# A change to a kernel

A Trainium2 kernel in raw Bass. Each change is traced through the code before it is run; then its result is given, and at the end why.

## The inputs

From the reference program:

~~~python
kernel_name = 'mk_adj_ffn_d1_adj_256_90e4c5'
~~~

The reference program's inputs, by name, type and shape:

~~~text
x: float32 [4096, 256]
adj: float32 [4096, 4096]
L0_gnn_W: float32 [256, 256]
L0_gnn_a: float32 [512]
L0_ffn_Wr: float32 [256, 8]
L0_ffn_br: float32 [8]
L0_ffn_ln_g: float32 [8, 256]
L0_ffn_ln_b: float32 [8, 256]
L0_ffn_W1: float32 [8, 256, 1024]
L0_ffn_b1: float32 [8, 1024]
L0_ffn_W2: float32 [8, 1024, 256]
L0_ffn_b2: float32 [8, 256]
~~~

## The kernel

This version passes the check below. Parts that the changes do not touch are left out, as marked.

~~~python
from contextlib import ExitStack
import concourse.bass as bass
from concourse import mybir
ALU = mybir.AluOpType
ACT = mybir.ActivationFunctionType
F32 = mybir.dt.float32
F16 = mybir.dt.float16
BF16 = mybir.dt.bfloat16
U32 = mybir.dt.uint32
I32 = mybir.dt.int32
P = 128
SLOPE = 0.2
LN_EPS = 1e-5
MASKED = 1.0e15
LOSCALE = 1024.0
DUMP = 256
PSCALE = 1024.0
def build(nc, x, adj, gnn_w, gnn_a, w_r, b_r, ln_g, ln_b, w1, b1, w2, b2, out):
    N, D = x.shape
    E = w_r.shape[1]
    HID = w1.shape[2]
    T = N // P
    KD = D // P
    HC = HID // P
    G = 4
    GJ = T // G
    GW = GJ * P
    HALF = N // 2
    S = 2
    R = S * P
    REGION = N + R
    ROW = D + 4
    RB = 4
    NBATCH = T // RB
    RING = 2 * RB
    XRING = 6
    CHUNKS = 4
    CW = KD * HID // 2
    GS = G - 1
    TS = GS * GJ
    XC = 8
    TC = T // XC
    NB = 2 * N // R
    FT = NB + E - 1
    NSEG = 2 * E
    XR = 4
    assert D == 256 and HID == 1024 and E == 8 and CW == 1024 and T % 4 == 0 and NB % XR == 0
    rows_dram = nc.dram_tensor("rows_dram", [E * REGION, ROW], F32, kind="Internal").ap()
    wsplit_dram = nc.dram_tensor("wsplit_dram", [E * CHUNKS, P, 2 * CW], F16, kind="Internal").ap()
# ... lines 50 to 54 left out
    with ExitStack() as ctx:
        def sb(name, shape, dt, stack=ctx):
            return stack.enter_context(nc.sbuf_tensor(name, shape, dt))
        def sem(name):
            return ctx.enter_context(nc.semaphore(name))
        def row_like(buffer, start, width):
            return buffer[:, start:start + width]
        tp = [ctx.enter_context(nc.psum_tensor(f"tp{u}", [P, GW], F32)) for u in range(2)]
        acc = [ctx.enter_context(nc.psum_tensor(f"acc{u}", [P, 2 * D], F32)) for u in range(2)]
        xt_ps = ctx.enter_context(nc.psum_tensor("xt_ps", [P, 512], F32))
        rt_ps = ctx.enter_context(nc.psum_tensor("rt_ps", [P, 512], F32))
# ... lines 66 to 84 left out
        wh32 = sb("wh32", [P, GJ, D], F32, front)
        pt_hi = [sb(f"pt_hi{g}", [P, GW], F16, front) for g in range(GS)]
        pt_lo = [sb(f"pt_lo{g}", [P, GW], F16, front) for g in range(GS)]
        pt32 = sb("pt32", [P, GW], F32, front)
        x_late = sb("x_late", [P, N], F32, front)
        wsp = [sb(f"wsp{q}", [P, 2 * CW], F16, front) for q in range(CHUNKS)]
        xnt_b = sb("xnt_b", [P, 2 * D], F32, front)
        xnt = [row_like(xnt_b, u * D, D) for u in range(2)]
# ... lines 93 to 201 left out
        s_t = sem("p_transposed")
        s_hi = sem("p_hi_done")
        s_lo = sem("p_lo_done")
        s_av = sem("av_done")
        s_x1 = sem("x1_step")
# ... lines 207 to 209 left out
        s_xlp = sem("xl_t_in_psum")
        s_xlt = sem("xl_t_in_sbuf")
        s_nb = sem("row_shift_done")
        s_g2 = sem("logit_scale_done")
# ... lines 214 to 225 left out
        s_wc = [sem(f"w_chunk_hi_loaded{q}") for q in range(CHUNKS)]
        s_wsp = sem("w_chunk_split")
        s_wst = [sem(f"w_chunk_stored{q}") for q in range(CHUNKS)]
        s_tab = sem("table_done")
        s_tail_in = sem("tail_rows_done")
# ... lines 231 to 252 left out
        def chain(eng, sem_, base):
            n = [0]
            def link(ins):
                n[0] += 1
                ins.then_inc(sem_, 1)
                eng.wait_ge(sem_, base + n[0])
            return link, n
        X1 = 4
        TOP = 4
        def halves(t):
            return S if not isinstance(t, int) or t < NB else 1
        def total(t, each):
            return each * S * t if not isinstance(t, int) or t <= NB else each * (S * NB + t - NB)
        def after(o, k, more):
            return XR * o + k + more, (k + more) % XR, o + (k + more) // XR
        def tiles(eng, body):
            for t in range(XR):
                body(t // XR, t % XR)
            with eng.Fori(1, NB // XR - 1) as o:
                for k in range(XR):
                    body(o, k)
            for t in range(NB - XR, FT):
                body(t // XR, t % XR)
        def apart(eng):
            eng.sem_inc(s_apart, 1)
        def within(i, first, last):
            return not isinstance(i, int) or first <= i <= last
        TO = T // 2
        def chunks(chunk):
            for c in range(XC + 1):
                chunk(c, c * TC)
        def in_batch(b):
            return 0 <= b < NBATCH
        def x_tile(i):
            return x_early[:, i, :] if i < T // 2 else x_rest[:, i - T // 2, :]
        @block.sync
        def _(sp):
            for c in range(XC):
                dst = x_early if c < XC // 2 else x_rest
                at = (c % (XC // 2)) * TC
                sp.dma_start(dst[:, at:at + TC, :], x_view[:, c * TC:(c + 1) * TC, :]).then_inc(s_x[c], 16)
                if c == 0:
                    sp.dma_start(wcat[:, :, 0:D], gnn_w.rearrange("(k p) n -> p k n", p=P)).then_inc(s_par, 16)
                    sp.dma_start(a_rep[:, :, :],
                                 gnn_a.rearrange("(o k d) -> o k d", o=1, k=2).broadcast_to([P, 2, D])).then_inc(s_par, 16)
            def load_adj(i, h):
                sp.dma_start(adj_sb[:, h * HALF:(h + 1) * HALF], adj_tiles[i, :, h * HALF:(h + 1) * HALF]).then_inc(s_adj[h], 16)
            def load_w(e, q):
                src = w1_view[e, q] if q < 2 else w2_view[e, q - 2]
                dst = wf[q]
                if q >= 2:
                    dst = dst.rearrange("p (c d) -> p c d", d=D)
                sp.dma_start(dst, src).then_inc(s_wf[q], 16)
            def store_w(e, q):
                sp.wait_ge(s_wsp, CHUNKS * e + q + 1)
                sp.dma_start(wsplit_dram[CHUNKS * e + q], wsp[q][:, :]).then_inc(s_wst[q], 16)
            load_adj(0, 0)
            load_adj(0, 1)
            with nc.allow_non_contiguous_dma(reason="one column for each partition"):
                sp.dma_start(g_cols[:, :, :], ln_g.rearrange("e (k p) -> p e k", p=P)).then_inc(s_par2, 16)
                sp.dma_start(b_cols[:, :, :], ln_b.rearrange("e (k p) -> p e k", p=P)).then_inc(s_par2, 16)
                sp.dma_start(b1_cols[:, :, :], b1.rearrange("e (c p) -> p e c", p=P)).then_inc(s_par2, 16)
            sp.dma_start(w_r_sb[:, :, :], w_r.rearrange("(k p) e -> p k e", p=P)).then_inc(s_par2, 16)
            sp.dma_start(b_r_rep[:, :], b_r.rearrange("(o e) -> o e", o=1).broadcast_to([P, E])).then_inc(s_par2, 16)
            def store_x1(n):
                sp.wait_ge(s_x1, X1 * n + 3)
                sp.dma_start(out_view[:, n, :], x1[n % XRING][:, :]).then_inc(s_out, 16)
            def load_x1(n):
                if n >= XRING:
                    sp.wait_ge(s_row, n - XRING + 1)
                    sp.wait_ge(s_out, 16 * (n - XRING + 2))
                sp.dma_start(x1[n % XRING][:, :], x_view[:, n, :]).then_inc(s_xr[n % XRING], 16)
            def tile_step(i):
                e, q = i // CHUNKS, i % CHUNKS
                if i >= CHUNKS:
                    store_x1(i - CHUNKS)
                if i + 1 < T:
                    for h in range(2):
                        sp.wait_ge(s_mk[h], i + 1)
                        load_adj(i + 1, h)
                if e > 0:
                    store_w(e - 1, q)
                load_w(e, q)
                load_x1(i)
            sp.wait_ge(s_pc, 8)
            sp.dma_start(out[N:N + R, :].rearrange("(s p) d -> p s d", p=P),
                         zrow[:, 0:S * D].rearrange("p (s d) -> p s d", s=S)).then_inc(s_out, 16)
            sp.wait_ge(s_xnt_ps, T)
            for i in range(T):
                tile_step(i)
                if i == CHUNKS:
                    sp.dma_start(b2_rep[:, :], b2.rearrange("(o e) d -> o (e d)", o=1).broadcast_to([P, E * D])).then_inc(s_b2, 16)
            for q in range(CHUNKS):
                store_w(E - 1, q)
            def load_chunk(j):
                sp.dma_start(w_sb[:, j * 2 * CW:(j + 1) * 2 * CW], wsplit_dram[j]).then_inc(s_we[j // CHUNKS], 16)
            for h in range(2):
                sp.wait_ge(s_mk[h], T)
            for q in range(CHUNKS):
                sp.wait_ge(s_wst[q], 16 * E)
                load_chunk(q)
            sp.wait_ge(s_b, T)
            for q in range(CHUNKS):
                load_chunk(CHUNKS + q)
            for n in range(T - CHUNKS, T):
                store_x1(n)
            sp.wait_ge(s_tail_in, 1)
            for k in range(0, E, 2):
                row = sp.value_load(tail_row[0:1, k:k + 1], min_val=0, max_val=E * REGION - R)
                sp.dma_start(rows_dram[bass.ds(row, R), :].rearrange("(s p) d -> p s d", p=P),
                             zrow[:, :].rearrange("p (s d) -> p s d", s=S)).then_inc(s_tail, 16)
            sp.wait_ge(s_tail, 16 * E)
            for r in range(RING):
                sp.wait_ge(s_sc[r], 32 * T // RING)
            sp.wait_ge(s_av, G * T)
            sp.wait_ge(s_tab, 1)
            for r in range(XR):
                sp.wait_ge(s_xs[r], 16)
            for e in range(E):
                sp.wait_ge(s_we[e], 16 * CHUNKS)
                sp.sem_inc(s_wr, CHUNKS)
                if 0 < e < E - 1:
                    for q in range(CHUNKS):
                        load_chunk(CHUNKS * (e + 1) + q)
            sp.wait_ge(s_ysc, total(FT, 16))
        @block.gpsimd
        def _(pool):
# ... lines 380 to 408 left out
            def cast_w(e, q):
                if e > 0:
                    pool.wait_ge(s_wst[q], 16 * e)
                src = w1_view[e, q] if q < 2 else w2_view[e, q - 2]
                dst = wsp[q][:, 0:CW]
                if q >= 2:
                    dst = dst.rearrange("p (c d) -> p c d", d=D)
                pool.dma_start(dst, src).then_inc(s_wc[q], 16)
            def w_rest(e, q):
                pool.wait_ge(s_wf[q], 16 * e + 16)
                pool.wait_ge(s_wc[q], 16 * e + 16)
                pool.tensor_tensor(wf[q], wf[q], wsp[q][:, 0:CW], ALU.subtract).then_inc(s_wp, 1)
            def row_scales(b):
                m = mv[b % 2]
                r = rs[b % 2]
                pool.wait_ge(s_mv1, RB * b + RB)
                pool.tensor_scalar(va[:, 0:RB], m[:, :, 1], 1.0 + LN_EPS, LN_EPS * LN_EPS, ALU.mult, ALU.add).then_inc(s_ve, 1)
                pool.tensor_scalar(va[:, RB:2 * RB], m[:, :, 1], 1.0, LN_EPS, ALU.mult, ALU.add).then_inc(s_ve, 1)
                pool.wait_ge(s_ve, 2 * b + 2)
                pool.tensor_tensor(r[:, :], va[:, :], half_neg[:, 0:2 * RB], ALU.pow).then_inc(s_r1, 1)
                pool.wait_ge(s_r1, b + 1)
                pool.tensor_tensor(mr[:, :], m[:, :, 0], r[:, 0:RB], ALU.mult).then_inc(s_mr, 1)
                pool.tensor_tensor(gs[:, :], va[:, 0:RB], r[:, 0:RB], ALU.mult).then_inc(s_mr, 1)
                pool.wait_ge(s_mr, 2 * b + 1)
                pool.tensor_scalar(nb[b % 2][:, :], mr[:, :], -1.0, 0.0, ALU.mult, ALU.add).then_inc(s_nb, 1)
                pool.wait_ge(s_mr, 2 * b + 2)
                pool.tensor_tensor(g2[b % 2][:, :], gs[:, :], r[:, RB:2 * RB], ALU.mult).then_inc(s_g2, 1)
            def gates(b):
                at = RB * (b % 2)
                row = rows[:, at:at + RB, :]
                pool.wait_ge(s_ge, b + 1)
                pool.tensor_scalar(both[:, :], exp_gap[:, :], 1.0, 1.0, ALU.mult, ALU.add).then_inc(s_gt, 1)
                pool.tensor_copy(row[:, :, D], dest[:, RB * b:RB * b + RB]).then_inc(s_meta, 1)
                pool.wait_ge(s_gt, 4 * b + 1)
                pool.tensor_tensor(first[:, :], both[:, :], neg_one[:, :], ALU.pow).then_inc(s_gt, 1)
                pool.wait_ge(s_top2, TOP * b + 3)
                pool.tensor_scalar(row[:, :, D + 3], idxf[:, :, 0], 1.0, 1.0, ALU.mult, ALU.add).then_inc(s_meta, 1)
                pool.wait_ge(s_gt, 4 * b + 2)
                pool.tensor_tensor(row[:, :, D + 1], exp_gap[:, :], first[:, :], ALU.mult).then_inc(s_gt, 1)
                pool.wait_ge(s_gt, 4 * b + 3)
                pool.tensor_tensor(row[:, :, D + 2], first[:, :], row[:, :, D + 1], ALU.subtract).then_inc(s_gt, 1)
            def scatter_rows(b, k):
                pool.wait_ge(s_slot, b + 1)
                pool.wait_ge(s_meta, 2 * b + 2)
                pool.wait_ge(s_gt, 4 * b + 4)
                for c in range(2):
                    pool.indirect_dma_start(
                        out=rows_dram[:, :], out_offset=bass.IndirectOffsetOnAxis(ap=slot[b % 2][:, k, c:c + 1], axis=0),
                        in_=rows[:, RB * (b % 2) + k, :], in_offset=None).then_inc(s_sc[RB * (b % 2) + k], 16)
            def attend(i):
                b, q = i // RB - 2, i % RB
                if in_batch(b):
                    if q == 0:
                        gates(b)
                    scatter_rows(b, q)
                if q == 0 and in_batch(b + 1):
                    row_scales(b + 1)
                if i + 1 < T:
                    w_rest((i + 1) // CHUNKS, (i + 1) % CHUNKS)
                if i + 2 < T:
                    cast_w((i + 2) // CHUNKS, (i + 2) % CHUNKS)
            cast_w(0, 0)
            cast_w(0, 1)
            w_rest(0, 0)
            for i in range(T + RB):
                attend(i)
            gates(NBATCH - 1)
            for k in range(RB):
                scatter_rows(NBATCH - 1, k)
            for r in range(RING):
                pool.wait_ge(s_sc[r], 32 * T // RING)
            for q in range(CHUNKS):
                pool.wait_ge(s_wst[q], 16 * E)
            pool.wait_ge(s_av, G * T)
            pool.wait_ge(s_tab, 1)
            pool.iota(dump[:, :], [[P, S]], base=N, channel_multiplier=1,
                      allow_small_or_imprecise_dtypes=True).then_inc(s_du, 1)
            pool.wait_ge(s_du, 1)
            def index(t, r, o):
                e = pool.value_load(table_e[0:1, bass.ds(t, 1)], min_val=0, max_val=E - 1)
                pool.wait_ge(s_xs[r], 16 * o + 16)
                apart(pool)
                ns = halves(t)
                for s in range(ns):
                    pool.tensor_scalar(dz[:, s:s + 1], xs[r][:, s, D + 3:D + 4], 0.0, dump[:, s:s + 1], ALU.is_equal,
                                       ALU.mult).then_inc(s_dz, 1)
                pool.tensor_copy(expert[:, :], iota_e1[:, bass.ds(e, 1)]).then_inc(s_ex, 1)
                pool.wait_ge(s_dz, total(t + 1, 1))
                apart(pool)
                for s in range(ns):
                    pool.tensor_scalar(yidx[r][:, s:s + 1], xs[r][:, s, D:D + 1], 1.0, dz[:, s:s + 1], ALU.mult,
                                       ALU.add).then_inc(s_yi, 1)
                pool.wait_ge(s_ex, t + 1)
                apart(pool)
                for s in range(ns):
# ... lines 504 to 508 left out
            def scatter_y(t, r):
                pool.wait_ge(s_yi, total(t + 1, 1))
                pool.wait_ge(s_y, t + 1)
                if within(t, 1, FT):
                    pool.wait_ge(s_ysc, total(t, 16))
                apart(pool)
                for s in range(halves(t)):
                    pool.indirect_dma_start(
                        out=out[:, :], out_offset=bass.IndirectOffsetOnAxis(ap=yidx[r][:, s:s + 1], axis=0),
                        in_=y_sb[r % 2][:, s, :], in_offset=None, compute_op=ALU.add).then_inc(s_ysc, 16)
            def ffn(o, k):
                if within(XR * o + k, 0, FT - 3):
                    index(*after(o, k, 2))
                scatter_y(XR * o + k, k)
# ... lines 523 to 527 left out
        def _(pe):
            pe.wait_ge(s_pc, 8)
            def project_t(i, k4):
                u = k4 % 2
                pe.wait_ge(s_xn, i + 1)
                if within(i, 2, T):
                    pe.wait_ge(s_xnt, i - 1)
                for k in range(KD):
                    m = pe.transpose(tp[u][:, k * P:(k + 1) * P], xn4[k4][:, k * P:(k + 1) * P], ident[:, :])
                m.then_inc(s_xnt_ps, 1)
            def project(i, u):
                pe.wait_ge(s_xnt, i + 1)
                if within(i, 2, T):
                    pe.wait_ge(s_whl, i - 1)
                    pe.wait_ge(s_tr, 2 * i - 2)
                for k in range(KD):
                    pe.matmul(tp[u][:, 512:512 + D + 2], xnt[u][:, k * P:(k + 1) * P], wcat[:, k, :],
                              start=(k == 0), stop=(k == KD - 1))
                for k in range(KD):
                    m = pe.matmul(acc[u][:, 0:P], wa_rep[:, k, :], xnt[u][:, k * P:(k + 1) * P],
                                  start=(k == 0), stop=(k == KD - 1))
                m.then_inc(s_wh, 1)
            def first_steps(c, start):
                for k in range(min(TC, T + 2 - start)):
                    first_step(start + k, k)
            def first_step(i, k):
                u = k % 2
                if within(i, 0, T - 1):
                    project_t(i, k)
                if isinstance(i, int) and i == 1:
                    pe.wait_ge(s_wa, 1)
                if within(i, 1, T):
                    project(i - 1, 1 - u)
            chunks(first_steps)
            def p_transpose(i, u, g):
                if g % 2 == 0:
                    pe.wait_ge(s_e[g // 2], i + 1)
                if g == 1:
                    if within(i, 1, T):
                        pe.wait_ge(s_hi, G * i)
                elif g > 1 or within(i, 1, T):
                    pe.wait_ge(s_lo, GS * i + max(g - 1, 0))
                for c in range(GJ):
                    m = pe.transpose(tp[g % 2][:, c * P:(c + 1) * P], sc[u][:, (GJ * g + c) * P:(GJ * g + c + 1) * P], ident[:, :])
                m.then_inc(s_t, 1)
            def av(i, u, g):
                o = acc[u][:, 0:D]
                if g < GS:
                    pe.wait_ge(s_lo, GS * i + g + 1)
                else:
                    pe.wait_ge(s_hi, G * i + G)
                if g == 0 and within(i, 2, T):
                    pe.wait_ge(s_x1, X1 * (i - 2) + 3)
                for c in range(GJ):
                    j = GJ * g + c
                    cols = slice(c * P, (c + 1) * P)
                    if g < GS:
                        pe.matmul(o, pt_hi[g][:, cols], wh[:, j, 0, :], start=(j == 0), stop=False)
                        pe.matmul(o, pt_hi[g][:, cols], wh[:, j, 1, :], start=False, stop=False)
                        m = pe.matmul(o, pt_lo[g][:, cols], wh[:, j, 0, :], start=False, stop=False)
                    else:
                        m = pe.matmul(o, pt32[:, cols], wh32[:, c, :], start=False, stop=(c == GJ - 1))
                m.then_inc(s_av, 1)
            def router_t(b, h):
                pe.wait_ge(s_row, RB * b + 2 * h + 2)
                for j in range(2):
                    for k in range(KD):
                        m = pe.transpose(xt_ps[:, (j * KD + k) * P:(j * KD + k + 1) * P],
                                         rows[:, RB * (b % 2) + 2 * h + j, k * P:(k + 1) * P], ident[:, :])
                m.then_inc(s_xlp, 1)
            def router_mm(b, h):
                pe.wait_ge(s_xlt, 2 * b + h + 1)
                if b > 0:
                    pe.wait_ge(s_slot, b)
                for j in range(2):
                    o = rt_ps[:, (2 * h + j) * E:(2 * h + j + 1) * E]
                    for k in range(KD):
                        m = pe.matmul(o, xnt_b[:, (j * KD + k) * P:(j * KD + k + 1) * P], w_r_sb[:, k, :], start=(k == 0),
                                      stop=(k == KD - 1))
                m.then_inc(s_lg, 1)
            def router_pos(b):
                pe.wait_ge(s_oh, b + 1)
                for k in range(RB):
                    o = rt_ps[:, 64 + k * E:64 + (k + 1) * E]
                    pe.matmul(o, tri[:, :], oh[:, k, :], start=True, stop=(k == 0))
                    for j in range(k):
                        pe.matmul(o, ones[:, :], oh[:, j, :], start=False, stop=(j == k - 1))
                for k in range(RB):
                    m = pe.matmul(rt_ps[:, 64 + RB * E:64 + RB * E + E], ones[:, :], oh[:, k, :], start=(k == 0), stop=(k == RB - 1))
                m.then_inc(s_pos, 1)
            def attend(i):
                u, b, q = i % 2, i // RB - 1, i % RB
                now = i < T
                if now:
                    p_transpose(i, u, 0)
                    p_transpose(i, u, 1)
                if 1 <= i <= T:
                    av(i - 1, 1 - u, 3)
                if in_batch(b) and q in (1, 2):
                    router_t(b, q - 1)
                if now:
                    av(i, u, 0)
                if in_batch(b) and q in (1, 2):
                    router_mm(b, q - 1)
                if in_batch(b) and q == 3:
                    router_pos(b)
                if now:
                    p_transpose(i, u, 2)
                    av(i, u, 1)
                    p_transpose(i, u, 3)
                    av(i, u, 2)
            pe.wait_ge(s_whl, T)
            for i in range(T + RB):
                attend(i)
            def ffn_t(t, r, o):
                pe.wait_ge(s_xs[r], 16 * o + 16)
                if within(t, 1, FT):
                    pe.wait_ge(s_xg, t)
                ns = halves(t)
                for k in range(KD):
                    for s in range(ns):
                        m = pe.transpose(xt_ps[:, (k * ns + s) * P:(k * ns + s + 1) * P], xs[r][:, s, k * P:(k + 1) * P],
                                         ident[:, :])
                m.then_inc(s_xtp, 1)
            def expert_of(t):
                return pe.value_load(table_e[0:1, bass.ds(t, 1)], min_val=0, max_val=E - 1)
            def up(t):
                e = expert_of(t)
                pe.wait_ge(s_wr, e * CHUNKS + CHUNKS)
                pe.wait_ge(s_xh, t + 1)
                rt = halves(t) * P
                for c in range(HC):
                    if c % (HC // 2) == 0 and within(t, 1, FT):
                        pe.wait_ge(s_ge1, 2 * t - 1 + c // (HC // 2))
                    o = tp[c // 4][:, (c % 4) * rt:(c % 4 + 1) * rt]
                    for k in range(KD):
                        at = e * (CHUNKS * 2 * CW) + k * 2 * CW + c * P
                        w_hi = w_sb[:, bass.ds(at, P)]
                        w_lo = w_sb[:, bass.ds(at + CW, P)]
                        cols = slice(k * rt, (k + 1) * rt)
                        pe.matmul(o, w_hi, x_hi[:, cols], start=(k == 0), stop=False)
# ... lines 669 to 694 left out
            def ffn(o, k):
                t = XR * o + k
                if within(t, 0, FT - 2):
                    up(t + 1)
                if within(t, 0, FT - 3):
                    ffn_t(*after(o, k, 2))
                down(t, k % 2)
            tiles(pe, ffn)
        @block.scalar
        def _(act):
            def mask(n, u, h):
                act.wait_ge(s_adj[h], 16 * (n + 1))
                if within(n, 2, T):
                    act.wait_ge(s_b, n - 1)
                cols = slice(h * HALF, (h + 1) * HALF)
                act.activation(bias_sb[u][:, cols], adj_sb[:, cols], ACT.Relu, bias=big[:, 0:1], scale=-3.0e38).then_inc(s_mk[h], 1)
            def first_steps(c, start):
                if XC - 2 <= c < XC:
                    mask(0, 0, c - XC + 2)
                for k in range(min(TC, T + 2 - start)):
                    first_step(start + k, k % 2)
# ... lines 716 to 730 left out
            chunks(first_steps)
            def exps(n, u, h):
                if h == 0:
                    act.wait_ge(s_b, n + 1)
                cols = slice(h * HALF, (h + 1) * HALF)
                act.activation(sc[u][:, cols], sc[u][:, cols], ACT.Exp, bias=mn[u][:, 0:1], scale=-1.0,
                               accum_out=rsum[u][:, h:h + 1]).then_inc(s_e[h], 1)
            def p_hi(i, g):
                act.wait_ge(s_t, G * i + g + 1)
                if within(i, 1, T):
                    act.wait_ge(s_av, G * i + g - 3)
                dst = pt_hi[g] if g < GS else pt32
                act.activation(dst[:, :], tp[g % 2][:, :], ACT.Copy, scale=PSCALE).then_inc(s_hi, 1)
            def normalise(b, k):
                act.wait_ge(s_nb, b + 1)
                if b > 1:
                    act.wait_ge(s_sc[RB * (b % 2) + k], 32 * (b // 2))
                at = RB * (b % 2) + k
                act.activation(rows[:, at, 0:D], x1[(RB * b + k) % XRING][:, :], ACT.Identity, bias=nb[b % 2][:, k:k + 1],
                               scale=rs[b % 2][:, k:k + 1]).then_inc(s_row, 1)
            def gate_exp(b):
                act.wait_ge(s_top, b + 1)
                if b > 0:
                    act.wait_ge(s_gt, 4 * b)
                act.activation(exp_gap[:, :], gap_l[:, :], ACT.Exp).then_inc(s_ge, 1)
            def w_scaled(n):
                q = n % CHUNKS
                act.wait_ge(s_wp, n + 1)
                act.activation(wsp[q][:, CW:2 * CW], wf[q], ACT.Copy, scale=LOSCALE).then_inc(s_wsp, 1)
            def router(b, h):
                act.wait_ge(s_xlp, 2 * b + h + 1)
                if b + h > 0:
                    act.wait_ge(s_lg, 2 * b + h)
                act.activation(xnt_b[:, :], xt_ps[:, :], ACT.Copy).then_inc(s_xlt, 1)
            def attend(i):
                u, b, q = i % 2, i // RB - 1, i % RB
                now = i < T
                ahead = i + 2 < T
                if now:
                    p_hi(i, 0)
                    p_hi(i, 1)
                if ahead:
                    mask(i + 2, u, 0)
                if in_batch(b) and q in (1, 2):
                    router(b, q - 1)
                if in_batch(b) and q == 3:
                    gate_exp(b)
                if ahead:
                    mask(i + 2, u, 1)
                if now:
                    p_hi(i, 2)
                if i + 1 < T:
                    exps(i + 1, 1 - u, 0)
                if now:
                    p_hi(i, 3)
                if i + 1 < T:
                    exps(i + 1, 1 - u, 1)
                if now:
                    w_scaled(i)
                if in_batch(b) and q == 0:
                    for k in range(RB):
                        normalise(b, k)
            mask(1, 1, 0)
            mask(1, 1, 1)
            exps(0, 0, 0)
            exps(0, 0, 1)
            for i in range(T + RB):
                attend(i)
            act.wait_ge(s_tail_in, 1)
            for k in range(1, E, 2):
                row = act.value_load(tail_row[0:1, k:k + 1], min_val=0, max_val=E * REGION - R)
                act.dma_start(rows_dram[bass.ds(row, R), :].rearrange("(s p) d -> p s d", p=P),
                              zrow[:, :].rearrange("p (s d) -> p s d", s=S)).then_inc(s_tail, 16)
            def load_x(t, r, o):
                if within(t, XR, FT):
                    act.wait_ge(s_xtp, t - XR + 1)
                    act.wait_ge(s_wt, t - XR + 1)
                row = act.value_load(table_row[0:1, bass.ds(t, 1)], min_val=0, max_val=E * REGION - R)
                ns = halves(t)
                act.dma_start(xs[r][:, 0:ns, :],
                              rows_dram[bass.ds(row, ns * P), :].rearrange("(s p) d -> p s d", p=P)).then_inc(s_xs[r], 16)
            def expert_of(t):
                return act.value_load(table_e[0:1, bass.ds(t, 1)], min_val=0, max_val=E - 1)
            def scaled(t):
                e = expert_of(t)
                act.wait_ge(s_xtp, t + 1)
                if within(t, 1, FT):
                    act.wait_ge(s_xh, t)
                rt = halves(t) * P
                for k in range(KD):
                    ins = act.activation(xg[:, k * rt:(k + 1) * rt], xt_ps[:, k * rt:(k + 1) * rt], ACT.Identity,
                                         bias=b_cols[:, bass.ds(e, 1), k], scale=g_cols[:, bass.ds(e, 1), k])
                ins.then_inc(s_xg, 1)
            def gelu(t, half):
                e = expert_of(t)
                act.wait_ge(s_g1, 2 * t + 1 + half)
                if half == 0 and within(t, 1, FT):
                    act.wait_ge(s_hh, t)
                rt = halves(t) * P
                for c in range(half * HC // 2, (half + 1) * HC // 2):
                    ins = act.activation(hf[:, c * rt:(c + 1) * rt], tp[half][:, (c % 4) * rt:(c % 4 + 1) * rt], ACT.Gelu,
                                         bias=b1_cols[:, bass.ds(e, 1), c])
                ins.then_inc(s_ge1, 1)
# ... lines 834 to 836 left out
            for q in range(CHUNKS):
                act.wait_ge(s_wst[q], 16 * E)
            act.wait_ge(s_tail, 16 * E)
            act.wait_ge(s_av, G * T)
# ... lines 841 to 846 left out
            def ffn(o, k):
                t = XR * o + k
                if within(t, 0, FT - 2):
                    gelu(t + 1, 0)
                if within(t, 0, FT - 3):
                    scaled(t + 2)
                if within(t, 0, FT - 2):
                    gelu(t + 1, 1)
                if within(t, 0, FT - XR - 1):
                    load_x(*after(o, k, XR))
            tiles(act, ffn)
        @block.vector
        def _(dve):
            link, n = chain(dve, s_ds, 0)
            link(dve.memset(big[:, :], MASKED))
            def project_a():
                dve.wait_ge(s_par, 16 * 2)
                dve.wait_ge(s_pc, 8)
                for k in range(KD):
                    for h in range(2):
                        ins = dve.tensor_tensor_reduce(wjunk[k][:, h * D:(h + 1) * D], wcat[:, k, 0:D], a_rep[:, h, :], 1.0, 0.0,
                                                       ALU.mult, ALU.add, wcat[:, k, D + h:D + h + 1])
                link(ins)
                for k in range(KD):
                    ins = dve.tensor_scalar(wa_rep[:, k, :], ones[:, :], wcat[:, k, D + 1:D + 2], None, ALU.mult)
                ins.then_inc(s_wa, 1)
            def stats(i):
                dve.bn_stats(bst[:, i, :], x_tile(i)).then_inc(s_st, 1)
# ... lines 875 to 888 left out
            def normalise(i, k):
                if within(i, TC, T):
                    dve.wait_ge(s_xnt_ps, i - TC + 1)
                dve.tensor_scalar(xn4[k][:, :], x_tile(i), mean[:, i:i + 1], rstd[:, i:i + 1],
                                  ALU.subtract, ALU.mult).then_inc(s_xn, 1)
            def first_steps(c, start):
                more = c + 1 < XC
                for k in range(min(TC, T + 2 - start)):
                    if k == 0 and more:
                        moments(c + 1)
                    if k == 2 and more:
                        dve.wait_ge(s_rstd, c + 2)
                        dve.wait_ge(s_mean, c + 2)
# ... lines 902 to 907 left out
            def first_step(i, k):
                if within(i, 0, T - 3):
                    normalise(i + 2, (k + 2) % TC)
                if within(i, 2, T + 1):
                    n, u = i - 2, k % 2
                    dve.wait_ge(s_whh, n + 1)
                    ins = dve.tensor_copy(s_col[:, n:n + 1], tp[u][:, 512 + D:512 + D + 1])
                    if n < TS:
                        ins = dve.tensor_tensor(wh[:, n, 1, :], tp[u][:, 512:512 + D], wh[:, n, 0, :], ALU.subtract)
                    ins.then_inc(s_whl, 1)
# ... lines 918 to 937 left out
            def scores(n, u, h):
                if within(n, 2, T):
                    dve.wait_ge(s_t, G * (n - 2) + 2 * h + 2)
                cols = slice(h * HALF, (h + 1) * HALF)
                dve.scalar_tensor_tensor(out=sc[u][:, cols], in0=t_row[:, cols], scalar=s_col8[:, bass.ds(n, 1)],
                                         in1=t2_row[:, cols], op0=ALU.add, op1=ALU.min).then_inc(s_c, 1)
            def masked(n, u):
                dve.wait_ge(s_c, 2 * n + 2)
                dve.wait_ge(s_dg, n + 1)
                apart(dve)
                dve.tensor_tensor_reduce(sc[u][:, :], sc[u][:, :], bias_sb[u][:, :], 1.0, 3.0e38,
                                         ALU.add, ALU.min, mn[u][:, 0:1]).then_inc(s_b, 1)
            def diagonal(n, u):
                for h in range(2):
                    dve.wait_ge(s_mk[h], n + 1)
                diag = bias_sb[u][:, n * P:(n + 1) * P]
                dve.tensor_tensor(diag, diag, off_diag[:, :], ALU.mult).then_inc(s_dg, 1)
            def p_lo(i, g):
                dve.wait_ge(s_hi, G * i + g + 1)
                dve.scalar_tensor_tensor(out=pt_lo[g][:, :], in0=tp[g % 2][:, :], scalar=PSCALE, in1=pt_hi[g][:, :],
                                         op0=ALU.mult, op1=ALU.subtract).then_inc(s_lo, 1)
            def row_sum(n, u):
                dve.wait_ge(s_e[1], n + 1)
                dve.tensor_scalar(rinv[:, 0:1], rsum[u][:, 0:1], rsum[u][:, 1:2], PSCALE, ALU.add, ALU.mult).then_inc(s_x1, 1)
            def row_reciprocal(n):
                dve.wait_ge(s_x1, X1 * n + 1)
                dve.reciprocal(rinv[:, 1:2], rinv[:, 0:1]).then_inc(s_x1, 1)
            def add_attention(n, u):
                x = x1[n % XRING]
                dve.wait_ge(s_av, G * n + G)
                dve.wait_ge(s_x1, X1 * n + 2)
                dve.wait_ge(s_xr[n % XRING], 16 * (n // XRING + 1))
                dve.scalar_tensor_tensor(out=x[:, :], in0=acc[u][:, 0:D], scalar=rinv[:, 1:2], in1=x[:, :],
                                         op0=ALU.mult, op1=ALU.add).then_inc(s_x1, 1)
            def stats1(n):
                dve.wait_ge(s_x1, X1 * n + 3)
                dve.bn_stats(bs1[:, :], x1[n % XRING][:, :]).then_inc(s_x1, 1)
            def moments1(n):
                b = n // RB
                dve.wait_ge(s_x1, X1 * n + 4)
                if b > 1:
                    dve.wait_ge(s_nb, b - 1)
                dve.bn_aggr(mv[b % 2][:, n % RB, :], bs1[:, :]).then_inc(s_mv1, 1)
            def each(col, width):
                return col.rearrange("p (k a) -> p k a", a=1).broadcast_to([P, RB, width])
            def every(row):
                return row.rearrange("p (a e) -> p a e", a=1).broadcast_to([P, RB, E])
            def logits(b):
                dve.wait_ge(s_lg, 2 * b + 2)
                dve.wait_ge(s_g2, b + 1)
                dve.tensor_tensor(lg[:, :, :], rt_ps[:, 0:RB * E].rearrange("p (k e) -> p k e", e=E), each(g2[b % 2][:, :], E),
                                  ALU.mult).then_inc(s_lgm, 1)
                dve.wait_ge(s_lgm, 2 * b + 1)
                dve.tensor_tensor(lg[:, :, :], lg[:, :, :], every(b_r_rep[:, :]), ALU.add).then_inc(s_lgm, 1)
            def largest(b):
                dve.wait_ge(s_lgm, 2 * b + 2)
                for k in range(RB):
                    ins = dve.max(top8[:, k, :], lg[:, k, :])
                ins.then_inc(s_top2, 1)
            def experts(b):
                dve.wait_ge(s_top2, TOP * b + 1)
                for k in range(RB):
                    ins = dve.max_index(idx8[:, k, :], top8[:, k, :], lg[:, k, :])
                ins.then_inc(s_top2, 1)
            def keep_top(b):
                if b > 0:
                    dve.wait_ge(s_ge, b)
                    dve.wait_ge(s_meta, 2 * b)
                dve.tensor_tensor(gap_l[:, :], top8[:, :, 1], top8[:, :, 0], ALU.subtract).then_inc(s_top, 1)
                dve.wait_ge(s_top2, TOP * b + 2)
                dve.tensor_copy(idxf[:, :, :], idx8[:, :, 0:2]).then_inc(s_top2, 1)
            def one_hots(b):
                dve.wait_ge(s_top2, TOP * b + 3)
                dve.tensor_tensor(oh1[:, :, :], every(iota_e[:, :]), idxf[:, :, 0:1].broadcast_to([P, RB, E]), ALU.is_equal)
                dve.tensor_tensor(oh2[:, :, :], every(iota_e[:, :]), idxf[:, :, 1:2].broadcast_to([P, RB, E]),
                                  ALU.is_equal).then_inc(s_top2, 1)
                dve.wait_ge(s_top2, TOP * b + 4)
                dve.tensor_tensor(oh[:, :, :], oh1[:, :, :], oh2[:, :, :], ALU.add).then_inc(s_oh, 1)
            def choose_rows(b):
                dve.wait_ge(s_pos, b + 1)
                dve.tensor_tensor(posb[:, :, :], rt_ps[:, 64:64 + RB * E].rearrange("p (k e) -> p k e", e=E), every(count[:, :]),
                                  ALU.add).then_inc(s_next, 1)
                dve.wait_ge(s_next, 3 * b + 1)
                dve.tensor_tensor(count[:, :], rt_ps[:, 64 + RB * E:64 + RB * E + E], count[:, :], ALU.add)
                dve.tensor_tensor(junk[0][:, :, :], oh1[:, :, :], posb[:, :, :], ALU.mult)
                dve.tensor_tensor(junk[1][:, :, :], oh2[:, :, :], posb[:, :, :], ALU.mult).then_inc(s_next, 1)
                dve.wait_ge(s_next, 3 * b + 2)
                for c in range(2):
                    ins = dve.tensor_reduce(slotf[:, :, c], junk[c][:, :, :], mybir.AxisListType.X, ALU.add)
                ins.then_inc(s_next, 1)
                dve.wait_ge(s_next, 3 * b + 3)
                if b > 1:
                    for k in range(RB):
                        dve.wait_ge(s_sc[RB * (b % 2) + k], 32 * (b // 2))
                dve.tensor_copy(slot[b % 2][:, :, :], slotf[:, :, :]).then_inc(s_slot, 1)
            def attend(i):
                u = i % 2
                v = 1 - u
                now, ahead, behind = i < T, i + 1 < T, 1 <= i <= T
                b, q = i // RB - 1, i % RB
                here = in_batch(b)
                if behind:
                    row_sum(i - 1, v)
                if ahead:
                    diagonal(i + 1, v)
                if behind:
                    row_reciprocal(i - 1)
                if now:
                    p_lo(i, 0)
                    p_lo(i, 1)
                if ahead:
                    masked(i + 1, v)
                if behind:
                    add_attention(i - 1, v)
                    stats1(i - 1)
                if here and q == 2:
                    logits(b)
                if behind:
                    moments1(i - 1)
                if here and q == 2:
                    largest(b)
                if now:
                    p_lo(i, 2)
                if here and q == 2:
                    experts(b)
                if i + 2 < T:
                    scores(i + 2, u, 0)
                if here and q == 2:
                    keep_top(b)
                    one_hots(b)
                if here and q == 3:
                    choose_rows(b)
                if i + 2 < T:
                    scores(i + 2, u, 1)
            diagonal(0, 0)
            for h in range(2):
                scores(0, 0, h)
            masked(0, 0)
            for h in range(2):
                scores(1, 1, h)
            for i in range(T + RB):
                attend(i)
            dve.wait_ge(s_slot, NBATCH)
            dve.tensor_copy(tail_row[0:1, :], count[0:1, :]).then_inc(s_tail_in, 1)
            dve.wait_ge(s_t, G * T)
            link, n = chain(dve, s_ds, base)
            cnt, half, pair_n, odd, all_odd, end2, twice = (small[0:1, k * E:(k + 1) * E] for k in range(7))
            size, cum, one, jump_n = (small[0:1, (8 + 2 * k) * E:(10 + 2 * k) * E] for k in range(4))
            as_int = twice.bitcast(I32)
            link(dve.scalar_tensor_tensor(out=cnt, in0=iota_e[0:1, :], scalar=-float(REGION), in1=count[0:1, :], op0=ALU.mult, op1=ALU.add))
            link(dve.tensor_scalar(as_int, cnt, P / 2 - 0.5, 1.0 / P, ALU.add, ALU.mult))
            link(dve.tensor_copy(half, as_int))
            link(dve.tensor_scalar(as_int, half, -0.5, 0.5, ALU.add, ALU.mult))
            link(dve.tensor_copy(pair_n, as_int))
            link(dve.scalar_tensor_tensor(out=odd, in0=pair_n, scalar=-2.0, in1=half, op0=ALU.mult, op1=ALU.add))
            link(dve.tensor_reduce(all_odd[:, 0:1], odd, mybir.AxisListType.X, ALU.min))
            link(dve.tensor_tensor(pair_n[:, E - 1:E], pair_n[:, E - 1:E], all_odd[:, 0:1], ALU.add))
            link(dve.tensor_tensor(odd[:, E - 1:E], odd[:, E - 1:E], all_odd[:, 0:1], ALU.subtract))
            dve.tensor_scalar(size[:, 0:E], pair_n, 2.0, None, ALU.mult)
            dve.tensor_copy(size[:, E:NSEG], odd)
            link(dve.memset(one, 1.0))
            link(dve.tensor_tensor_scan(cum, one, size, 0.0, ALU.mult, ALU.add))
            dve.tensor_scalar(jump_n[:, 0:E], pair_n, -float(R), float(REGION), ALU.mult, ALU.add)
            dve.tensor_scalar(jump_n[:, E:NSEG], odd, -float(P), float(REGION), ALU.mult, ALU.add)
            link(dve.tensor_tensor(end2[:, 0:E - 1], pair_n[:, 1:E], pair_n[:, 0:E - 1], ALU.subtract))
            dve.tensor_tensor(end2[:, E - 1:E], pair_n[:, 0:1], cnt[:, 0:1], ALU.bypass)
            link(dve.tensor_scalar(end2[:, 0:E - 1], end2[:, 0:E - 1], float(R), None, ALU.mult))
            link(dve.tensor_tensor(jump_n[:, E:NSEG - 1], jump_n[:, E:NSEG - 1], end2[:, 0:E - 1], ALU.add))
            link(dve.tensor_scalar(end2[:, E - 1:E], end2[:, E - 1:E], float(R), -float(E * REGION), ALU.mult, ALU.add))
            link(dve.tensor_tensor(jump_n[:, E - 1:E], jump_n[:, E - 1:E], end2[:, E - 1:E], ALU.add))
            ended, jump = (tb[0:1, k * NSEG * FT:(k + 1) * NSEG * FT].rearrange("o (k t) -> o k t", k=NSEG) for k in range(2))
            ex, row, past, place, late = (tb[0:1, (2 * NSEG + k) * FT:(2 * NSEG + k + 1) * FT] for k in range(5))
            pairs = cum[:, E - 1:E]
# ... lines 1111 to 1132 left out
            for q in range(CHUNKS):
                dve.wait_ge(s_wst[q], 16 * E)
            def split_x(t):
                dve.wait_ge(s_xg, t + 1)
                if within(t, 1, FT):
                    dve.wait_ge(s_g1, 2 * t)
                cols = slice(0, halves(t) * KD * P)
                dve.tensor_copy(x_hi[:, cols], xg[:, cols]).then_inc(s_xc, 1)
                dve.tensor_scalar(x_down[:, cols], xg[:, cols], 1.0 / LOSCALE, None, ALU.mult).then_inc(s_xc, 1)
                dve.wait_ge(s_xc, 2 * t + 2)
                dve.tensor_tensor(x_lo[:, cols], xg[:, cols], x_hi[:, cols], ALU.subtract).then_inc(s_xh, 1)
            def split_h(t, u):
                dve.wait_ge(s_ge1, 2 * t + 2)
                if within(t, 2, FT):
                    dve.wait_ge(s_down, t - 1)
                cols = slice(0, halves(t) * HC * P)
                dve.tensor_copy(h_hi[u][:, cols], hf[:, cols]).then_inc(s_hc, 1)
                dve.wait_ge(s_hc, t + 1)
                dve.tensor_tensor(h_lo[u][:, cols], hf[:, cols], h_hi[u][:, cols], ALU.subtract).then_inc(s_hh, 1)
# ... lines 1152 to 1173 left out
            def ffn(o, k):
                t = XR * o + k
                if within(t, 0, FT - 3):
                    split_x(t + 2)
                if within(t, 0, FT - 2):
                    split_h(t + 1, (k + 1) % 2)
                result(t, k)
            tiles(dve, ffn)
_INS = ["x", "adj", "L0_gnn_W", "L0_gnn_a", "L0_ffn_Wr", "L0_ffn_br", "L0_ffn_ln_g", "L0_ffn_ln_b",
        "L0_ffn_W1", "L0_ffn_b1", "L0_ffn_W2", "L0_ffn_b2"]
def kernel(**inputs):
# ... lines 1185 to 1190 left out
    for name in _INS:
        a = _np.ascontiguousarray(inputs[name])
        arrays[f"in_{name}"] = a
        args.append(nc.dram_tensor(f"in_{name}", a.shape, _mybir.dt.from_np(a.dtype), kind="ExternalInput").ap())
    n, d = inputs["x"].shape
    args.append(nc.dram_tensor("out_0", (n + DUMP, d), _mybir.dt.float32, kind="ExternalOutput").ap())
# ... lines 1197 to 1200 left out
~~~

## The check

Each version is built for the chip and then run in the instruction-level simulator with its race detector on. The run must end, and the outputs must be finite and agree with the reference within bounds. A version can fail by a data race, a semaphore race, a deadlock, NaN or inf, wrong values, a read of memory that it has not written, or a refusal by the build. The simulator fills memory that was never written with NaN and refuses most reads of bytes that still belong to an earlier tile. The race detector takes semaphore waits and drains, with what follows from them, as order. Queue order serves between TensorE's matmuls and transposes, except in the row-tile case below; on another engine it does not order a compute instruction's write after an earlier compute instruction's read, whatever the distance. It also counts as data races, when nothing orders them, two engines on one PSUM bank and 32-partition quadrant, reads included; two matmuls from different row tiles of one tiling mode into one bank and quadrant; and two Pool instructions in which different Q7 cores both read or both write the same 16 partitions, the cores being counted from each operand's start partition. A wait on an engine's compute instruction covers its earlier compute instructions. Most reads of SBUF or PSUM bytes last written under another tensor's name are refused, padding included.

## Change 1, to the kernel above

~~~diff
--- before.py
+++ after.py
@@ -303,9 +303,9 @@
                 if q >= 2:
                     dst = dst.rearrange("p (c d) -> p c d", d=D)
                 sp.dma_start(dst, src).then_inc(s_wf[q], 16)
-            def store_w(e, q):
-                sp.wait_ge(s_wsp, CHUNKS * e + q + 1)
-                sp.dma_start(wsplit_dram[CHUNKS * e + q], wsp[q][:, :]).then_inc(s_wst[q], 16)
+            def store_w(j):
+                sp.wait_ge(s_wsp, j + 1)
+                sp.dma_start(wsplit_dram[j], wsp[j % CHUNKS][:, :]).then_inc(s_wst[j % CHUNKS], 16)
             load_adj(0, 0)
             load_adj(0, 1)
             with nc.allow_non_contiguous_dma(reason="one column for each partition"):
@@ -330,8 +330,8 @@
                     for h in range(2):
                         sp.wait_ge(s_mk[h], i + 1)
                         load_adj(i + 1, h)
-                if e > 0:
-                    store_w(e - 1, q)
+                if i >= 3:
+                    store_w(i - 3)
                 load_w(e, q)
                 load_x1(i)
             sp.wait_ge(s_pc, 8)
@@ -342,8 +342,8 @@
                 tile_step(i)
                 if i == CHUNKS:
                     sp.dma_start(b2_rep[:, :], b2.rearrange("(o e) d -> o (e d)", o=1).broadcast_to([P, E * D])).then_inc(s_b2, 16)
-            for q in range(CHUNKS):
-                store_w(E - 1, q)
+            for j in range(T - 3, T):
+                store_w(j)
             def load_chunk(j):
                 sp.dma_start(w_sb[:, j * 2 * CW:(j + 1) * 2 * CW], wsplit_dram[j]).then_inc(s_we[j // CHUNKS], 16)
             for h in range(2):
@@ -456,15 +456,15 @@
                         out=rows_dram[:, :], out_offset=bass.IndirectOffsetOnAxis(ap=slot[b % 2][:, k, c:c + 1], axis=0),
                         in_=rows[:, RB * (b % 2) + k, :], in_offset=None).then_inc(s_sc[RB * (b % 2) + k], 16)
             def attend(i):
-                b, q = i // RB - 2, i % RB
+                b, q = (i - 1) // RB - 2, (i - 1) % RB
                 if in_batch(b):
                     if q == 0:
                         gates(b)
                     scatter_rows(b, q)
-                if q == 0 and in_batch(b + 1):
-                    row_scales(b + 1)
                 if i + 1 < T:
                     w_rest((i + 1) // CHUNKS, (i + 1) % CHUNKS)
+                if i % RB == 0 and in_batch(i // RB - 1):
+                    row_scales(i // RB - 1)
                 if i + 2 < T:
                     cast_w((i + 2) // CHUNKS, (i + 2) % CHUNKS)
             cast_w(0, 0)
@@ -562,11 +562,12 @@
             def p_transpose(i, u, g):
                 if g % 2 == 0:
                     pe.wait_ge(s_e[g // 2], i + 1)
-                if g == 1:
-                    if within(i, 1, T):
-                        pe.wait_ge(s_hi, G * i)
-                elif g > 1 or within(i, 1, T):
-                    pe.wait_ge(s_lo, GS * i + max(g - 1, 0))
+                if g == 0 and i > 0:
+                    pe.wait_ge(s_lo, GS * i)
+                if g == 1 and i > 0:
+                    pe.wait_ge(s_hi, G * i)
+                if g > 1:
+                    pe.wait_ge(s_lo, GS * i + g - 1)
                 for c in range(GJ):
                     m = pe.transpose(tp[g % 2][:, c * P:(c + 1) * P], sc[u][:, (GJ * g + c) * P:(GJ * g + c + 1) * P], ident[:, :])
                 m.then_inc(s_t, 1)
@@ -590,6 +591,8 @@
                 m.then_inc(s_av, 1)
             def router_t(b, h):
                 pe.wait_ge(s_row, RB * b + 2 * h + 2)
+                if b + h > 0:
+                    pe.wait_ge(s_xlt, 2 * b + h)
                 for j in range(2):
                     for k in range(KD):
                         m = pe.transpose(xt_ps[:, (j * KD + k) * P:(j * KD + k + 1) * P],
@@ -622,20 +625,23 @@
                     p_transpose(i, u, 0)
                     p_transpose(i, u, 1)
                 if 1 <= i <= T:
+                    av(i - 1, 1 - u, 2)
                     av(i - 1, 1 - u, 3)
-                if in_batch(b) and q in (1, 2):
-                    router_t(b, q - 1)
+                if in_batch(b) and q == 1:
+                    router_t(b, 0)
                 if now:
+                    p_transpose(i, u, 2)
                     av(i, u, 0)
-                if in_batch(b) and q in (1, 2):
-                    router_mm(b, q - 1)
+                if in_batch(b) and q == 1:
+                    router_mm(b, 0)
+                    router_t(b, 1)
                 if in_batch(b) and q == 3:
                     router_pos(b)
                 if now:
-                    p_transpose(i, u, 2)
+                    p_transpose(i, u, 3)
                     av(i, u, 1)
-                    p_transpose(i, u, 3)
-                    av(i, u, 2)
+                if in_batch(b) and q == 1:
+                    router_mm(b, 1)
             pe.wait_ge(s_whl, T)
             for i in range(T + RB):
                 attend(i)
@@ -771,22 +777,22 @@
                     p_hi(i, 1)
                 if ahead:
                     mask(i + 2, u, 0)
-                if in_batch(b) and q in (1, 2):
-                    router(b, q - 1)
+                if i + 1 < T:
+                    exps(i + 1, 1 - u, 0)
+                    exps(i + 1, 1 - u, 1)
+                if in_batch(b) and q == 1:
+                    router(b, 0)
+                if now:
+                    p_hi(i, 2)
+                    w_scaled(i)
+                if ahead:
+                    mask(i + 2, u, 1)
+                if in_batch(b) and q == 1:
+                    router(b, 1)
                 if in_batch(b) and q == 3:
                     gate_exp(b)
-                if ahead:
-                    mask(i + 2, u, 1)
-                if now:
-                    p_hi(i, 2)
-                if i + 1 < T:
-                    exps(i + 1, 1 - u, 0)
                 if now:
                     p_hi(i, 3)
-                if i + 1 < T:
-                    exps(i + 1, 1 - u, 1)
-                if now:
-                    w_scaled(i)
                 if in_batch(b) and q == 0:
                     for k in range(RB):
                         normalise(b, k)
@@ -1036,37 +1042,39 @@
                 now, ahead, behind = i < T, i + 1 < T, 1 <= i <= T
                 b, q = i // RB - 1, i % RB
                 here = in_batch(b)
+                if ahead:
+                    diagonal(i + 1, v)
                 if behind:
                     row_sum(i - 1, v)
                 if ahead:
-                    diagonal(i + 1, v)
+                    masked(i + 1, v)
                 if behind:
                     row_reciprocal(i - 1)
                 if now:
                     p_lo(i, 0)
-                    p_lo(i, 1)
-                if ahead:
-                    masked(i + 1, v)
-                if behind:
-                    add_attention(i - 1, v)
-                    stats1(i - 1)
                 if here and q == 2:
                     logits(b)
-                if behind:
-                    moments1(i - 1)
+                if now:
+                    p_lo(i, 1)
                 if here and q == 2:
                     largest(b)
-                if now:
-                    p_lo(i, 2)
-                if here and q == 2:
-                    experts(b)
                 if i + 2 < T:
                     scores(i + 2, u, 0)
                 if here and q == 2:
+                    experts(b)
+                if behind:
+                    add_attention(i - 1, v)
+                if here and q == 3:
                     keep_top(b)
                     one_hots(b)
-                if here and q == 3:
-                    choose_rows(b)
+                if behind:
+                    stats1(i - 1)
+                if q == 0 and in_batch(b - 1):
+                    choose_rows(b - 1)
+                if behind:
+                    moments1(i - 1)
+                if now:
+                    p_lo(i, 2)
                 if i + 2 < T:
                     scores(i + 2, u, 1)
             diagonal(0, 0)
@@ -1077,6 +1085,7 @@
                 scores(1, 1, h)
             for i in range(T + RB):
                 attend(i)
+            choose_rows(NBATCH - 1)
             dve.wait_ge(s_slot, NBATCH)
             dve.tensor_copy(tail_row[0:1, :], count[0:1, :]).then_inc(s_tail_in, 1)
             dve.wait_ge(s_t, G * T)
~~~

### Trace

Step 1, the hunks in order.
- SP `store_w(j)`: one flat index; touches `wsp[j % CHUNKS]`, `s_wsp`, `s_wst`. In `tile_step` the store moves from index i-4 to i-3, and the tail stores become T-3..T-1.
- Pool `attend`: b and q come from `i - 1`; `row_scales` moves after `w_rest`. Touches `rows`, `slot`, `s_sc`, `s_slot`, `s_gt`, `s_meta`.
- PE `p_transpose`: waits are rewritten. `router_t` gains a wait on `s_xlt`. `attend` moves `av(.,2)` into the next trip and puts both router halves at q == 1.
- ACT `attend`: `exps`, `w_scaled`, `mask` and `router` are reordered.
- DVE `attend`: reordered; `keep_top` and `one_hots` move to q == 3, `choose_rows(b - 1)` to q == 0, with `choose_rows(NBATCH - 1)` after the loop.

Sizes: `tp` is used up to 4 slices of 256 columns, so GW is at least 1024. With GJ = 8 that gives T = 32, NBATCH = 8, RING = 8, G = 4, GS = 3. The counts below are worked for T = 32.

Step 2, SP stores. Is `wf[q]` free when `load_w` for step i overwrites it? Its last reader is `w_scaled(i-4)`. `store_w(i - 3)` waits `s_wsp >= i-2`, which covers `w_scaled(i-3)` and the earlier one, so yes. Coverage: i = 3..31 stores 0..28 and the tail stores 29, 30, 31, eight per `s_wst[q]`, 128 = 16*E. Cycle: `w_scaled(i-3)` sits in ACT trip i-3, while the `s_mk` wait just before already needs trip i-2. `cast_w(i+2)` needs store i-2, in SP step i+1. Closed.

Step 3, PE transposes. `tp[0]` at g = 0 was last read by `p_lo(i-1, 2)`; `s_lo >= 3i` covers it and, through `s_hi`, `p_hi(i-1, 2)`. `tp[1]` at g = 1 was last read by `p_hi(i-1, 3)`; `s_hi >= 4i` covers it. At g = 2 and g = 3 the waits are 3i+1 and 3i+2, which are `p_lo(i,0)` and `p_lo(i,1)`. These are the counts needed.

Step 4, the delayed `av`. Is `s_av` still counted in order? PE issues av(i-1,0), av(i-1,1), then in trip i av(i-1,2), av(i-1,3), av(i,0). The order is unchanged, so `p_hi` waiting for `4i+g-3` still means av(i-1,g). The `acc` groups do not interleave inside one bank: `acc[1-u]` finishes before `acc[u]` opens, and av(i,0) waits `s_x1 >= 4(i-2)+3`, the read of `acc[u]`.

Step 5, router on PE and ACT at i = 4b+5. PE: `router_t(b,0)`, `router_mm(b,0)`, `router_t(b,1)`, `router_mm(b,1)`. Does `router_t(b,1)` overwrite `xt_ps` under the ACT copy? The added wait `s_xlt >= 2b+1` orders it. `xnt_b` is rewritten by `router(b,1)` only after `s_lg >= 2b+1`. `router_t(b,0)` precedes transpose 2 on PE and `router(b,0)` precedes `p_hi(i,2)` on ACT, so neither waits on the other in a circle. `router_mm(b,0)` waits `s_slot >= b`, from `choose_rows(b-1)` in DVE trip 4b+4, which needs `s_pos` from PE trip 4b+3. No cycle.

Step 6, ACT and DVE reordering. `exps(i+1)` overwrites `rsum[1-u]` that `row_sum(i-1)` reads; it waits `s_b >= i+2`, and `masked(i+1)` is issued after `row_sum(i-1)`, so that wait covers the read. `s_x1` still runs sum, reciprocal, add, stats. `scores(i+2,u,0)` waits `s_t >= 4i+2`. `one_hots(b)` at 4b+7 overwrites `oh` after `choose_rows(b-1)` at 4b+4 waited on `s_pos`. `oh1` and `oh2` are read at 4b+8, before their next write at 4b+11. `choose_rows` runs for batch 0 at i = 8, batch 6 at i = 32 and batch 7 after the loop: eight in all.

Step 7, the Pool shift. Does every scatter still happen? The call loop is not altered:
`for i in range(T + RB): attend(i)`, then `gates(NBATCH - 1)` and `scatter_rows(NBATCH - 1, k)` for k = 0..3.
With `b, q = (i - 1) // RB - 2, (i - 1) % RB`:
- i = 0: -1 // 4 - 2 = -3, outside.
- i = 9: b = 0, q = 0, gates(0) and scatter(0,0); i = 12: scatter(0,3).
- i = 33: 32 // 4 - 2 = 6, q = 0; i = 34: q = 1; i = 35: q = 2, scatter(6,2).
- i = 36 would be b = 6, q = 3, but `range(36)` stops at 35.
After the loop only batch 7 is scattered, so `scatter_rows(6, 3)` is never issued. Before the change, i = 35 gave 35 // 4 - 2 = 6 and q = 3, so all of batch 6 fell inside the loop.

Step 8, who counts the missing scatter? `scatter_rows` raises `s_sc[RB * (b % 2) + k]` by 16 for each of two DMAs. Slot 3 is fed by batches 0, 2, 4 and 6 at k = 3. Now only 0, 2 and 4 feed it: 3 * 32 = 96. Pool then runs `for r in range(RING): pool.wait_ge(s_sc[r], 32 * T // RING)`, which asks for 128 of each slot. The Trainium skill says a DMA's semaphore reaches 16 once its data has landed; no more DMAs exist to raise slot 3 from 96. Could another increment fill it? The printed scatter is the only raise of `s_sc`, and the left-out Pool lines after the loop lie behind this wait. SP has the same wait, `sp.wait_ge(s_sc[r], 32 * T // RING)`, so it also stops.

Step 9, does something stop earlier? `normalise(b,k)` and `choose_rows(b)` wait for batch b-2, at most batch 5 for b = 7, whose last scatter is at Pool i = 4*5+12 = 32. They pass. `row_scales(7)` is at i = 32. `w_rest(4b+5)` before `row_scales(b)` needs SP step 4b+5, whose earlier `load_x1(4b+4)` needs only `s_row >= 4b-1`, from the previous batch. `keep_top(b)` waits `s_meta >= 2b` from gates(b-1) at Pool trip 4b+5, two trips ahead of its own trip 4b+7. No earlier stop and no unordered pair appears on the printed lines.

Step 10, weighing. The missing scatter follows from integer arithmetic on every schedule and for any T divisible by 4. Pool and SP stop at the slot-3 wait before the expert phase, so wrong values cannot be reached. An earlier race was looked for and not found. The forecast is a hang: `s_sc[3]` stays at 96 while 128 is awaited.

Verdict before the run: it deadlocks (chance of passing: 2 in 100).

### Result

The version deadlocked.

~~~text
DeadlockException: Deadlock detected!
simulate(): machine quiescent with 5 timeline(s) still parked — deadlock:
  The program has branches, so an instruction said to be still to come may never run.
  Core 0: DVE is stuck at I-18654 (EventSemaphore, just after kernel.py:1139): rows_scattered3 (Sem170) is 96 and must be >= 128. Everything found on this core that adds to it has run; PL I-1069 (DMACopy, kernel.py:455) is the last in program order.
  Core 0: SP is stuck at I-524 (EventSemaphore, just after kernel.py:362): rows_scattered3 (Sem170) is 96 and must be >= 128. Everything found on this core that adds to it has run; PL I-1069 (DMACopy, kernel.py:455) is the last in program order.
  Core 0: PE is stuck at I-6620 (EventSemaphore, just before kernel.py:655): rows_scattered3 (Sem170) is 96 and must be >= 128. Everything found on this core that adds to it has run; PL I-1069 (DMACopy, kernel.py:455) is the last in program order.
  Core 0: ACT is stuck at I-14576 (EventSemaphore, just after kernel.py:808): rows_scattered3 (Sem170) is 96 and must be >= 128. Everything found on this core that adds to it has run; PL I-1069 (DMACopy, kernel.py:455) is the last in program order.
  Core 0: PL is stuck at I-1248 (EventSemaphore, just after kernel.py:455): rows_scattered3 (Sem170) is 96 and must be >= 128. Everything found on this core that adds to it has run; PL I-1069 (DMACopy, kernel.py:455) is the last in program order.
~~~

## Trying a fix

Steps 7 and 8 found it: `rows_scattered3` is `s_sc[3]`, stopped at 96 of 128 on all five engines because `scatter_rows(6, 3)` falls on trip 36, beyond `range(T + RB)`. Pool needs one more trip; its `i - 1` shift stays.

~~~diff
--- before.py
+++ after.py
@@ -471,5 +471,5 @@
             cast_w(0, 1)
             w_rest(0, 0)
-            for i in range(T + RB):
+            for i in range(T + RB + 1):
                 attend(i)
             gates(NBATCH - 1)
~~~

Trip 36 gives b = 6, q = 3 and issues only the missing scatter: `in_batch(8)` is false, and both weight guards fail. Slot 3 then gets 4 * 32 = 128. The scatter's waits need `s_slot` 7, `s_meta` 14 and `s_gt` 28, all raised without batch 7's gates, so no cycle arises. The expert phase now runs for the first time, where a race or an overlay on left-out lines could still show; its printed order is unchanged, so a pass is likely. Chance of passing: 88 in 100.

The patched version passed the check.

The run confirms the repair: the version passed with the detector on, so nothing was hiding behind the hang in that run; it was not run on a chip. The patch cures the fault, since trip 36 issues the absent scatter, and no wait or order is added. It gives up no overlap and no part of the change. No other printed place needs mending: DVE's delayed `choose_rows` already has its call after the loop.

## Why change 1 failed

The rule is the code's own arithmetic: a body whose last work fell in the loop's last trip, once delayed by one trip, needs one more trip or an epilogue that issues what is left, and every wait must be matched by its increments. Before the change, trip 35 was the last of batch 6, so `range(T + RB)` and the epilogue for batch 7 met exactly. A chip would hang as well: no further DMA raises that semaphore, and the Trainium skill's page on debugging hangs names unsatisfiable semaphore waits as a cause.

The trace in hindsight. The forecast was right, and steps 7 and 8 decided it. Steps 8 and 10 name only Pool and SP as held; the message adds PE, ACT and DVE on the same semaphore, which the trace did not claim to exclude. Step 9's doubt about an earlier stop is settled: the last adding DMA ran and all engines reached this wait. T = 32 was inferred from slice bounds, and the 128 confirms it. Step 9's "needs only `s_row >= 4b-1`" leaves out the `s_out` wait in `load_x1`, which counts stores that SP has already issued, so its conclusion stands. The patched version's pass agrees with steps 2 to 6 and with the absence of an unordered pair in step 9.

To carry over. When a software-pipelined body is delayed by one trip through its index, recompute the last trip of its loop and the epilogue, and count the increments of each semaphore slot against its final wait.
